# A change to a kernel

A Trainium2 kernel in raw Bass. Each change is traced through the code before it is run; then its result is given, and at the end why.

## The inputs

From the reference program:

~~~python
kernel_name = 'mk_flamingo_gated_d1_seqx_r8_8a0301'
~~~

The reference program's inputs, by name, type and shape:

~~~text
x: float32 [128, 64, 128]
ctx_1024: float32 [128, 64, 128]
g_xattn: float32 [1]
g_ffn: float32 [1]
L0_xattn_W_q: float32 [128, 128]
L0_xattn_b_q: float32 [128]
L0_xattn_W_k: float32 [128, 128]
L0_xattn_b_k: float32 [128]
L0_xattn_W_v: float32 [128, 128]
L0_xattn_b_v: float32 [128]
L0_xattn_W_o: float32 [128, 128]
L0_xattn_b_o: float32 [128]
L0_ffn_w_red: float32 [128, 16]
L0_ffn_wg: float32 [8, 16]
L0_ffn_W1: float32 [8, 128, 256]
L0_ffn_b1: float32 [8, 256]
L0_ffn_W2: float32 [8, 256, 128]
L0_ffn_b2: float32 [8, 128]
~~~

## The kernel

This version passes the check below. Parts that the changes do not touch are left out, as marked.

~~~python
from contextlib import ExitStack
import concourse.bass as bass
from concourse import mybir
ALU = mybir.AluOpType
ACT = mybir.ActivationFunctionType
F32 = mybir.dt.float32
BF16 = mybir.dt.bfloat16
U32 = mybir.dt.uint32
I32 = mybir.dt.int32
AX_X = mybir.AxisListType.X
P = 128
D = 128
H = 16
DK = D // H
S = 64
B = 128
N = B * S
CU = 4
CT = CU * P
NC = N // CT
NU = N // P
RT = 4
HI = H // RT
EPS = 1e-5
ISC = float(DK) ** -0.5
NE = 8
GD = 16
HID = 256
HH = HID // P
NT = (N + NE * (P - 1)) // P
RW = D + 16
NX = NE + 1
DX = D + NX
R_MEAN, R_RSTD, R_GATE, R_ID = DX - 1, DX, DX + 1, DX + 2
ROWS = N + P
NB = 16
LAG1, LAG2, LAGV, LAGO = 4, 10, 11, 12
GROUPS = [(0, 12), (12, 24), (24, 36), (36, 44), (44, 52), (52, 56), (56, 60), (60, 64)]
LAST, LISTED = len(GROUPS) - 1, 3
EARLY = GROUPS[LISTED][1]
T1 = (EARLY * P - NE * (P - 1)) // P
T2 = NT - T1
SLOTS = NU + LAGO
def route_slots(g):
    r = GROUPS[g][1]
    if g <= LISTED:
        return r + 12, r + 13, r + 14, r + 17, r + 18, r + 19
    if g < LAST - 1:
        return r + 11, r + 12, r + 12, r + 13, r + 14, r + 15
    return r + 11, r + 11, r + 11, r + 12, r + 12, r + 13
def gated_block(nc, x, ctx_in, g_xattn, g_ffn, W_q, b_q, W_k, b_k, W_v, b_v, W_o, b_o, w_red, wg, W1, b1, W2, b2, out):
    es = ExitStack()
    with es:
        def sb(name, shape, dt=F32):
            return es.enter_context(nc.sbuf_tensor(name, shape, dt))
        def pb(name, shape, dt=F32):
            return es.enter_context(nc.psum_tensor(name, shape, dt))
        def sem(name):
            return es.enter_context(nc.semaphore(name))
        x_t = x.rearrange("(t two) s d -> (two s) t d", two=2)
        c_t = ctx_in.rearrange("(t two) s d -> (two s) t d", two=2)
        out_rows = out.rearrange("b s d -> (b s) d")
        records = nc.dram_tensor("records", [NE * ROWS + P, RW], F32, kind="Internal").ap()
        b2_parts = nc.dram_tensor("b2_parts", [3, NE * D], BF16, kind="Internal").ap()
        ident = sb("ident", [P, P])
        wq, wk = sb("wq", [P, D]), sb("wk", [P, D])
        wv = sb("wv", [P, 2, S])
        wqp, wkp = sb("wqp", [P, D]), sb("wkp", [P, D])
        brow, browp = sb("brow", [1, 2, D]), sb("browp", [1, 2, D])
        one, warm = sb("one", [1, 1]), sb("warm", [1, 1])
        b16 = sb("b16", [P, 2])
        bvc, bvb = sb("bvc", [P, 1]), sb("bvb", [P, D])
        bo, tgbo = sb("bo", [P, D]), sb("tgbo", [P, D])
        gx, tg, gf, tgf = (sb(n, [P, 1]) for n in ("gx", "tg", "gf", "tgf"))
        wox = sb("wox", [P, DX])
        wt = sb("wt", [P, 2, P])
        clog = sb("clog", [P, NX])
        kz = sb("kz", [P, 48])
        usum = sb("usum", [P, 8])
        usel = sb("usel", [P, CU, 2, S], BF16)
        imask = sb("imask", [P, 2], BF16)
        par, bkp, upar = sb("par", [P, 2]), sb("bkp", [P, 2]), sb("upar", [P, CU, 2])
        mhalf = sb("mhalf", [P, CU])
        wred, wredT = sb("wred", [P, GD]), sb("wredT", [GD, P])
        wgs, wgn, wg2 = (sb(n, [NE, GD]) for n in ("wgs", "wgn", "wg2"))
        wgT = sb("wgT", [GD, NE])
        nrm = sb("nrm", [NE, 4])
        wmean = sb("wmean", [GD, 2])
        wc = sb("wc", [P, 32])
        w1 = sb("w1", [P, NE, HID])
        w2 = sb("w2", [P, NE, HH, D])
        w1l = sb("w1l", [P, NE, HID])
        bw = sb("bw", [P, 8])
        bhl = sb("bhl", [P, 3, 8], BF16)
        br = sb("br", [P, 2, 8])
        b2s = sb("b2s", [P, NE, D], BF16)
        pick = sb("pick", [P, P], BF16)
        tri, ones = sb("tri", [P, P], BF16), sb("ones", [P, P], BF16)
        XR = sb("XR", [P, NU, RW])
        X = XR[:, :, 0:D]
        XC = [sb(f"XC{i}", [P, CU, D]) for i in range(3)]
        C = [sb(f"C{i}", [P, CU, D]) for i in range(2)]
        st, mv = sb("st", [P, CU, 6]), [sb(f"mv{i}", [P, CU, 2]) for i in range(2)]
        ve, rstd = sb("ve", [P, CU]), sb("rstd", [P, CU])
        std = [sb(f"std{i}", [P, CU]) for i in range(3)]
        gsq = [sb(f"gsq{i}", [P, CU]) for i in range(2)]
        gve, dev2, bmean = sb("gve", [P, CU]), sb("dev2", [P, D]), sb("bmean", [P, 2])
        xn = sb("xn", [P, CU, D])
        xT = [sb(f"xT{i}", [P, CT]) for i in range(2)]
        cT, xwT = sb("cT", [P, CT]), sb("xwT", [P, P])
        Qf = sb("Qf", [P, CT])
        qb = [sb(f"qb{i}", [P, CT], BF16) for i in range(2)]
        kb = sb("kb", [P, CT], BF16)
        kT = [sb(f"kT{i}", [P, CU, 2, 2, S]) for i in range(3)]
        Kd = [sb(f"Kd{i}", [P, HI, CT], BF16) for i in range(2)]
        Qd = [sb(f"Qd{i}", [P, 2, CT]) for i in range(3)]
        V = [sb(f"V{i}", [P, CU, H, 32]) for i in range(3)]
        mx = [sb(f"mx{i}", [P, RT, P // RT]) for i in range(2)]
        mS = [sb(f"mS{i}", [P, P], BF16) for i in range(2)]
        MD = [sb(f"MD{i}", [P, 2, P], BF16) for i in range(2)]
        PT = [sb(f"PT{i}", [P, H, S]) for i in range(2)]
        rec = sb("rec", [P, P])
        OT = [sb(f"OT{i}", [P, P]) for i in range(2)]
        rank, ebase = sb("rank", [P, NE]), sb("ebase", [P, NE])
        base = [sb(f"base{i}", [P, NE]) for i in range(len(GROUPS))]
        oh = sb("oh", [P, NU, NE], BF16)
        pos = sb("pos", [P, NU], U32)
        gn = max(b - a for a, b in GROUPS)
        ex, ey, ky = (sb(n, [P, gn, NE]) for n in ("ex", "ey", "ky"))
        col = sb("col", [P, 6, gn])
        blank = sb("blank", [P, RW])
        eid, row = sb("eid", [P, NT], I32), sb("row", [P, NT], I32)
        tile_i, tile_no = sb("tile_i", [P, T1], I32), sb("tile_no", [P, T1])
        cmpt = sb("cmpt", [P, T1, NE])
        rowf, rsum = sb("rowf", [P, T1]), sb("rsum", [P, T1])
        tl = sb("tl", [P, 10, NE])
        ti = sb("ti", [P, 2, NE], I32)
        edge = sb("edge", [P, NE + 1])
        bpos = sb("bpos", [P, NE], I32)
        rr = [sb(f"rr{i}", [P, RW]) for i in range(NB)]
        fo = [sb(f"fo{i}", [P, D]) for i in range(NB)]
        fx = [sb(f"fx{i}", [P, D]) for i in range(2)]
        fxT = [sb(f"fxT{i}", [P, P]) for i in range(2)]
        w1s = [sb(f"w1s{i}", [P, HID]) for i in range(2)]
        fgT = [sb(f"fgT{i}", [P, HH, P]) for i in range(2)]
        sc = pb("sc", [P, RT, 512])
        pv = pb("pv", [P, 512])
        m0, m1, m2 = (pb(n, [P, 512]) for n in ("m0", "m1", "m2"))
        x_in = [sem(f"x_in{i}") for i in range(3)]
        c_in = [sem(f"c_in{i}") for i in range(2)]
        qk_in, w_in = sem("qk_in"), sem("w_in")
        we_in, bp_out, bs_in, w1_in, w1_ok = (sem(n) for n in ("we_in", "bp_out", "bs_in", "w1_in", "w1_ok"))
        ident_ok, const_ok, zero_v, zero_p = sem("ident_ok"), sem("const_ok"), sem("zero_v"), sem("zero_p")
        pstep, one_ok = sem("pstep"), sem("one_ok")
        kz_ok, perm_ok, brow_ok, bvb_ok, sel_ok = (sem(n) for n in ("kz_ok", "perm_ok", "brow_ok", "bvb_ok", "sel_ok"))
        bcol_ps, b16_ok, tg_ok, bvo_ps, tgbo_ok = (sem(n) for n in ("bcol_ps", "b16_ok", "tg_ok", "bvo_ps", "tgbo_ok"))
        nrm_ok, wgn_ok, wgn_ps, wsum_ok, wgT_ok, wc_ps, wc_ok = (
            sem(n) for n in ("nrm_ok", "wgn_ok", "wgn_ps", "wsum_ok", "wgT_ok", "wc_ps", "wc_ok"))
        bhl_ok = sem("bhl_ok")
        chain = sem("chain")
        st_ok, mv_ok, ve_ok, rstd_ok, xn_ok, xb_ok = (
            sem(n) for n in ("st_ok", "mv_ok", "ve_ok", "rstd_ok", "xn_ok", "xb_ok"))
        xT_ps, cT_ps, xT_sb, cT_sb = (sem(n) for n in ("xT_ps", "cT_ps", "xT_sb", "cT_sb"))
        q_ps, k_ps, v_ps = (sem(n) for n in ("q_ps", "k_ps", "v_ps"))
        qb_ok, qf_ok, kb_ok, kT_ok, v_ok = (sem(n) for n in ("qb_ok", "qf_ok", "kb_ok", "kT_ok", "v_ok"))
        kd_in = [sem(f"kd_in{i}") for i in range(2)]
        qd_in = [sem(f"qd_in{i}") for i in range(3)]
        md_ok = sem("md_ok")
        imask_ok, par_ok, bkp_ok = sem("imask_ok"), sem("par_ok"), sem("bkp_ok")
        s1_ps, mxa_ok, mx_ok, mT_ps, mS_ok, s2_ps, pt_ok = (sem(n) for n in ("s1_ps", "mxa_ok", "mx_ok", "mT_ps", "mS_ok", "s2_ps", "pt_ok"))
        pv_ps, rec_ok, ot_ok, x1_ok = (sem(n) for n in ("pv_ps", "rec_ok", "ot_ok", "x1_ok"))
        gsq_ok, gve_ok, g_pay, xw_ps, xwT_ok, xwt_ps, lgx_ok = (
            sem(n) for n in ("gsq_ok", "gve_ok", "g_pay", "xw_ps", "xwT_ok", "xwt_ps", "lgx_ok"))
        wt_ps, wt_ok, woc_ps, wox_ok, std_ok, peak_ok, lead_ok = (
            sem(n) for n in ("wt_ps", "wt_ok", "woc_ps", "wox_ok", "std_ok", "peak_ok", "lead_ok"))
        diff_ok, ex_ok, oh_ok, cnt_ps, cnt_rd, pos_ok, gate_ok = (
            sem(n) for n in ("diff_ok", "ex_ok", "oh_ok", "cnt_ps", "cnt_rd", "pos_ok", "gate_ok"))
        rec_out, rec_late, fill_out, blank_out = (sem(n) for n in ("rec_out", "rec_late", "fill_out", "blank_out"))
        eid_ok, row_ok, bpos_ok = sem("eid_ok"), sem("row_ok"), sem("bpos_ok")
        r_in = [sem(f"r_in{i}") for i in range(NB)]
        scat = [sem(f"scat{i}") for i in range(NB)]
        f_xn, f_tr, f_xT, f_h, f_w, f_gT, f_o, f_out = (
            sem(n) for n in ("f_xn", "f_tr", "f_xT", "f_h", "f_w", "f_gT", "f_o", "f_out"))
        NQK, NWI, NWE = 4, 9, 1 + NE
        def pv_turn(k):
            return k - LAGV + 1
        def block_of(t, b):
            return slice(32 * t, 32 * t + 32), slice(S * b, S * b + S)
        def tokens(n, b):
            u = n % CU
            return slice(P * u + S * b, P * u + S * b + S)
        peak_at, lead_at, pick_at, count_at, place_at, gate_at = (
            {route_slots(g)[i]: g for g in range(LAST)} for i in range(6))
        sends = {8: (0, 4), 9: (3, 1), 10: (3, 1), 11: (3, 1), 12: (3, 1), 13: (3, 1), 14: (3, 1), 15: (8, 0), 16: (4, 4),
                 17: (4, 4), 18: (1, 7)}
        last_count = m0[:, 2 * P:2 * P + (GROUPS[LAST][1] - GROUPS[LAST][0] + 1) * NE]
        def first_of_four(i):
            return (i if i < T1 else i - T1) % 4 == 0
        def four(i):
            return range(i, min(i + 4, T1 if i < T1 else NT))
        block = es.enter_context(nc.Block())
        @block.sync
        def _(sp):
            def load_x(c):
                sp.dma_start(XC[c % 3][:, :, :], x_t[:, CU * c:CU * c + CU]).then_inc(x_in[c % 3], 16)
            def load_c(c):
                sp.dma_start(C[c % 2][:, :, :], c_t[:, CU * c:CU * c + CU]).then_inc(c_in[c % 2], 16)
            load_x(0)
            load_c(0)
            load_x(1)
            for p in range(2):
                sp.dma_start(wv[:, p, :].rearrange("k (h d) -> k h d", d=DK),
                             W_v.rearrange("k (h p d) -> p k h d", p=2, d=DK)[p]).then_inc(w_in, 16)
            sp.dma_start(wox[:, 0:D], W_o).then_inc(w_in, 16)
            sp.dma_start(gx[:, :], g_xattn.rearrange("(o n) -> o n", o=1).to_broadcast([P, 1])).then_inc(w_in, 16)
            sp.dma_start(gf[:, :], g_ffn.rearrange("(o n) -> o n", o=1).to_broadcast([P, 1])).then_inc(w_in, 16)
            sp.dma_start(bvc[:, :], b_v.rearrange("(n o) -> n o", o=1)).then_inc(w_in, 16)
            sp.dma_start(bo[:, :], b_o.rearrange("(o n) -> o n", o=1).to_broadcast([P, D])).then_inc(w_in, 16)
            sp.dma_start(wred[:, :], w_red).then_inc(w_in, 16)
            sp.dma_start(wgs[:, :], wg).then_inc(w_in, 16)
            load_c(1)
            load_x(2)
            sp.dma_start(bw[:, :], b2.rearrange("e (a b) -> (e a) b", b=8)).then_inc(we_in, 16)
            def weights(s):
                for e in range(2 * s - 2, 2 * s):
                    if 1 <= s < 5:
                        sp.dma_start(w1[:, e], W1[e]).then_inc(w1_in, 16)
                        sp.dma_start(w1l[:, e], W1[e, D - 1:D, :].to_broadcast([P, HID])).then_inc(w1_in, 16)
                for e in range(2 * s - 10, 2 * s - 8):
                    if 5 <= s < 9:
                        sp.dma_start(w2[:, e], W2.rearrange("e (m p) c -> e p m c", m=HH)[e]).then_inc(we_in, 16)
                if s == 5:
                    sp.wait_ge(bhl_ok, 1)
                    for r in range(3):
                        sp.dma_start(b2_parts[r].rearrange("(p b) -> p b", b=8), bhl[:, r, :]).then_inc(bp_out, 16)
                if s == 7:
                    sp.wait_ge(bp_out, 16 * 3)
                    sp.wait_ge(const_ok, 1)
                    sp.dma_start(b2s[0:3, :, :].rearrange("p e c -> p (e c)"), b2_parts).then_inc(bs_in, 16)
                if s == 9:
                    sp.wait_ge(w1_ok, 2)
                    sp.dma_start(w1[D - 1:D, :, :], b1.rearrange("(o e) h -> o e h", o=1)).then_inc(bs_in, 16)
            def next_loads(s):
                if s + 2 < NC:
                    sp.wait_ge(cT_ps, s + 1)
                    load_c(s + 2)
                if s + 3 < NC:
                    sp.wait_ge(xn_ok, s + 1)
                    sp.wait_ge(xb_ok, s + 1)
                    load_x(s + 3)
            for s in range(NC):
                if s:
                    next_loads(s)
                sp.wait_ge(kb_ok, s + 1)
                if s < 2:
                    sp.wait_ge(zero_v, 2 * s + 1)
                else:
                    sp.wait_ge(s1_ps, CU * (s - 1))
                for i in range(HI):
                    sp.dma_start(Kd[s % 2][i::HI, i, :], kb[i::HI, :]).then_inc(kd_in[s % 2], 16)
                sp.wait_ge(qf_ok, s + 1)
                if s < 3:
                    sp.wait_ge(zero_v, (2, 4, 5)[s])
                else:
                    sp.wait_ge(s2_ps, CU * (s - 2))
                for i in range(HI):
                    sp.dma_start(Qd[s % 3][i::HI, i // 2, :], Qf[i::HI, :]).then_inc(qd_in[s % 3], 16)
                if s == 0:
                    next_loads(s)
                weights(s)
            row_of = {}
            def record(i):
                q = i % NB
                if i >= NB:
                    sp.wait_ge(scat[q], 16 * (i // NB))
                if first_of_four(i):
                    row_of.update(zip(four(i), nc.values_load_multi_w_load_instructions(
                        row[0:1, four(i).start:four(i).stop], (mybir.EngineType.SP,), min_val=0, max_val=NE * ROWS,
                        skip_runtime_bounds_check_because="a count of rows, cut at the blank block's first")[1]))
                sp.dma_start(rr[q][:, :], records[bass.ds(row_of.pop(i), P), :]).then_inc(r_in[q], 16)
            sp.wait_ge(row_ok, 1)
            sp.wait_ge(rec_out, 16 * EARLY)
            for i in range(T1):
                record(i)
                e = (i - NB) // 2
                if i == NB:
                    sp.wait_ge(bpos_ok, 1)
                if (i - NB) % 2 == 0 and 0 <= e < NE:
                    r = sp.value_load(bpos[0:1, e:e + 1], min_val=0, max_val=NE * ROWS)
                    sp.dma_start(records[bass.ds(r, P), :], blank[:, :]).then_inc(blank_out, 16)
            sp.wait_ge(fill_out, 16)
            sp.wait_ge(blank_out, 16 * NE)
            sp.wait_ge(rec_late, 16 * (NU - EARLY))
            sp.wait_ge(row_ok, 2)
            for i in range(T1, NT):
                record(i)
            for q in range(NB):
                sp.wait_ge(scat[q], 16 * ((NT - 1 - q) // NB + 1))
        @block.gpsimd
        def _(pool):
            nc.gpsimd.memset(one[:, :], 1.0).then_inc(one_ok, 1)
            nc.gpsimd.memset(mhalf[:, :], -0.5)
            nc.gpsimd.memset(ident[:, :], 0.0).then_inc(pstep, 1)
            pool.wait_ge(pstep, 1)
            nc.gpsimd.affine_select(out=ident[:, :], in_=ident[:, :], compare_op=ALU.not_equal, fill=1.0, base=0,
                                    pattern=[[-1, P]], channel_multiplier=1).then_inc(ident_ok, 1)
            def deviation(c):
                pool.wait_ge(ve_ok, c + 1)
                nc.gpsimd.tensor_tensor(rstd[:, :], ve[:, :], mhalf[:, :], ALU.pow).then_inc(rstd_ok, 1)
                if c < 2:
                    nc.gpsimd.tensor_copy(XR[:, CU * c:CU * c + CU, R_MEAN], mv[c % 2][:, :, 0])
                else:
                    nc.gpsimd.tensor_scalar(XR[:, CU * c:CU * c + CU, R_MEAN], mv[c % 2][:, :, 0], bmean[:, 1:2], None, ALU.add)
                pool.wait_ge(rstd_ok, c + 1)
                if c >= 3:
                    pool.wait_ge(lgx_ok, c - 2)
                nc.gpsimd.tensor_tensor(std[c % 3][:, :], ve[:, :], rstd[:, :], ALU.mult).then_inc(std_ok, 1)
            def with_bias(c):
                if c < 2:
                    pool.wait_ge(std_ok, 2)
                    nc.gpsimd.tensor_scalar(XR[:, CU * c:CU * c + CU, R_MEAN], XR[:, CU * c:CU * c + CU, R_MEAN], bmean[:, 1:2], None,
                                            ALU.add)
                nc.gpsimd.tensor_tensor(X[:, CU * c:CU * c + CU, :], XC[c % 3][:, :, :],
                                        tgbo[:, :].rearrange("p (o d) -> p o d", o=1).to_broadcast([P, CU, D]),
                                        ALU.add).then_inc(xb_ok, 1)
            def norm(c):
                deviation(c)
                pool.wait_ge(xT_ps, c)
                for u in range(CU):
                    i = nc.gpsimd.tensor_scalar(xn[:, u, :], XC[c % 3][:, u, :], mv[c % 2][:, u, 0:1], rstd[:, u:u + 1],
                                                ALU.subtract, ALU.mult)
                i.then_inc(xn_ok, 1)
                if c == 2:
                    with_bias(1)
                with_bias(c)
            def gate_norm(c):
                pool.wait_ge(gsq_ok, CU * c + CU)
                if c >= 1:
                    pool.wait_ge(g_pay, c)
                nc.gpsimd.tensor_scalar(gve[:, :], gsq[c % 2][:, :], 1.0 / D, EPS, ALU.mult, ALU.add).then_inc(gve_ok, 1)
                pool.wait_ge(gve_ok, c + 1)
                nc.gpsimd.tensor_tensor(XR[:, CU * c:CU * c + CU, R_RSTD], gve[:, :], mhalf[:, :], ALU.pow).then_inc(g_pay, 1)
            def fold_bias(half):
                pool.wait_ge(w1_in, 16 * 2 * NE)
                r = slice(NE // 2 * half, NE // 2 * half + NE // 2)
                nc.gpsimd.tensor_tensor(w1[:, r, :], w1[:, r, :], w1l[:, r, :], ALU.subtract).then_inc(w1_ok, 1)
            def send(first, last):
                for u in range(first, last):
                    for g in range(len(GROUPS)):
                        if u == GROUPS[g][0]:
                            pool.wait_ge(pos_ok, g + 1)
                            pool.wait_ge(gate_ok, g + 1)
                    nc.gpsimd.indirect_dma_start(out=records, out_offset=bass.IndirectOffsetOnAxis(ap=pos[:, u:u + 1], axis=0),
                                                 in_=XR[:, u, :], in_offset=None).then_inc(rec_out if u < EARLY else rec_late, 16)
            nc.gpsimd.memset(V[0][:, :, :, :], 0.0).then_inc(zero_p, 1)
            nc.gpsimd.memset(V[1][:, :, :, :], 0.0).then_inc(zero_p, 1)
            deviation(0)
            deviation(1)
            pool.wait_ge(nrm_ok, 1)
            nc.gpsimd.tensor_tensor(nrm[:, 1:2], nrm[:, 0:1], nrm[:, 3:4], ALU.pow).then_inc(nrm_ok, 1)
            nc.gpsimd.memset(V[2][:, :, :, :], 0.0).then_inc(zero_p, 1)
            pool.wait_ge(tgbo_ok, 1)
            with_bias(0)
            def constants():
                nc.gpsimd.memset(tri[:, :], 1.0)
                nc.gpsimd.memset(ones[:, :], 1.0)
                nc.gpsimd.memset(blank[:, :], 0.0)
                nc.gpsimd.memset(XR[:, :, R_ID + 1:RW], 0.0)
                nc.gpsimd.memset(b2s[:, :, :].bitcast(U32), 0)
                nc.gpsimd.memset(pick[:, :].bitcast(U32), 0)
                for e in range(NE):
                    nc.gpsimd.memset(rank[:, e:e + 1], float(NE - e))
                    nc.gpsimd.memset(ebase[:, e:e + 1], float(ROWS * e))
                nc.gpsimd.iota(tile_i[:, :], pattern=[[1, T1]], base=0, channel_multiplier=0)
                nc.gpsimd.iota(pos[:, :].bitcast(I32), pattern=[[P, NU]], base=0, channel_multiplier=1).then_inc(pstep, 1)
                pool.wait_ge(pstep, 2)
                nc.gpsimd.affine_select(out=tri[:, :], in_=tri[:, :], compare_op=ALU.is_gt, fill=0.0, base=0,
                                        pattern=[[1, P]], channel_multiplier=-1)
                nc.gpsimd.memset(pick[0:3, :], 1.0)
                nc.gpsimd.tensor_copy(tile_no[:, :], tile_i[:, :])
                nc.gpsimd.tensor_copy(XR[:, :, R_ID].bitcast(I32), pos[:, :].bitcast(I32))
                nc.gpsimd.memset(blank[:, R_ID:R_ID + 1].bitcast(I32), N).then_inc(const_ok, 1)
                pool.wait_ge(const_ok, 1)
                pool.dma_start(records[NE * ROWS:NE * ROWS + P, :], blank[:, :]).then_inc(fill_out, 16)
            def spread(c):
                pool.wait_ge(mS_ok, c + 1)
                if c == 0:
                    pool.wait_ge(imask_ok, 1)
                if c >= 2:
                    pool.wait_ge(s2_ps, CU * (c - 1))
                nc.gpsimd.tensor_tensor(MD[c % 2][:, :, :],
                                        mS[c % 2][:, :].rearrange("p (o t) -> p o t", o=1).to_broadcast([P, 2, P]),
                                        imask[:, :].rearrange("p (i o) -> p i o", o=1).to_broadcast([P, 2, P]),
                                        ALU.mult).then_inc(md_ok, 1)
            sent = 0
            for s in range(NC + 4):
                if 2 <= s < NC + 2:
                    spread(s - 2)
                before, behind = sends.get(s, (0, 0))
                if before:
                    send(sent, sent + before)
                if 2 <= s + 1 < NC:
                    norm(s + 1)
                if s == 2:
                    constants()
                if s >= 4:
                    gate_norm(s - 4)
                if 6 <= s < 8:
                    fold_bias(s - 6)
                send(sent + before, sent + before + behind)
                sent += before + behind
            for i in range(NT):
                q = i % NB
                if i == 6:
                    send(*GROUPS[LAST])
                pool.wait_ge(f_out, i + 1)
                nc.gpsimd.indirect_dma_start(
                    out=out_rows, out_offset=bass.IndirectOffsetOnAxis(ap=rr[q][:, R_ID:R_ID + 1].bitcast(U32), axis=0),
                    in_=fo[q][:, :], in_offset=None, bounds_check=N - 1, oob_is_err=False).then_inc(scat[q], 16)
        @block.scalar
        def _(act):
            act.dma_start(wk[:, :], W_k).then_inc(qk_in, 16)
            act.dma_start(wq[:, :], W_q).then_inc(qk_in, 16)
            for i, b_ in enumerate((b_q, b_k)):
                act.dma_start(brow[:, i, :], b_.rearrange("(o n) -> o n", o=1)).then_inc(qk_in, 16)
            act.wait_ge(one_ok, 1)
            nc.scalar.activation(warm[:, :], one[:, :], ACT.Copy)
            act.wait_ge(qk_in, 16 * NQK)
            def permuted(w, wp):
                nc.scalar.activation(wp[:, :].rearrange("p (t d i) -> p t d i", t=RT, d=DK),
                                     w[:, :].rearrange("p (t i d) -> p t d i", t=RT, d=DK), ACT.Copy).then_inc(perm_ok, 1)
            def permuted_biases():
                for i in range(2):
                    b_ = nc.scalar.activation(browp[:, i, :].rearrange("o (t d i) -> o t d i", t=RT, d=DK),
                                              brow[:, i, :].rearrange("o (t i d) -> o t d i", t=RT, d=DK), ACT.Copy)
                b_.then_inc(brow_ok, 1)
            permuted(wk, wkp)
            def bias_columns():
                act.wait_ge(bcol_ps, 1)
                nc.scalar.mul(b16[:, 0:1], m2[:, 0:1], ISC)
                nc.scalar.activation(b16[:, 1:2], m2[:, 1:2], ACT.Copy).then_inc(b16_ok, 1)
                act.wait_ge(b16_ok, 1)
                act.wait_ge(par_ok, 1)
                nc.scalar.activation(bkp[:, :], par[:, :], ACT.Copy, scale=b16[:, 1:2]).then_inc(bkp_ok, 1)
                act.wait_ge(bkp_ok, 1)
            def gate_exp(g):
                m = GROUPS[g][1] - GROUPS[g][0]
                act.wait_ge(diff_ok, g + 1)
                nc.scalar.activation(ey[:, 0:m, :], ex[:, 0:m, :], ACT.Exp).then_inc(ex_ok, 1)
            def gate_tanh(g):
                m = GROUPS[g][1] - GROUPS[g][0]
                act.wait_ge(diff_ok, g + 1)
                nc.scalar.activation(ey[:, 0:m, :], ex[:, 0:m, :], ACT.Tanh, scale=0.5).then_inc(ex_ok, 1)
            def squares(n):
                c, u = n // CU, n % CU
                act.wait_ge(x1_ok, n + 1)
                if n >= 1:
                    act.wait_ge(gsq_ok, n)
                if c >= 2 and u == 0:
                    act.wait_ge(g_pay, c - 1)
                nc.scalar.activation(dev2[:, :], X[:, n, :], ACT.Square, bias=XR[:, n, R_MEAN:R_MEAN + 1], scale=-1.0,
                                     accum_out=gsq[c % 2][:, u:u + 1]).then_inc(gsq_ok, 1)
            def reduced_weights():
                act.wait_ge(wgn_ps, 1)
                nc.scalar.activation(wredT[:, :], m2[0:GD, 0:P], ACT.Copy, accum_out=wmean[:, 0:1]).then_inc(wsum_ok, 1)
                act.wait_ge(wsum_ok, 1)
                nc.scalar.mul(wmean[:, 1:2], wmean[:, 0:1], -1.0 / D).then_inc(wsum_ok, 1)
                nc.scalar.activation(wgT[:, :], m2[0:GD, P:P + NE], ACT.Copy).then_inc(wgT_ok, 1)
                act.wait_ge(wsum_ok, 2)
                nc.scalar.activation(wredT[:, :], m2[0:GD, 0:P], ACT.Identity, bias=wmean[:, 1:2]).then_inc(wgT_ok, 1)
            def gate_weights_end():
                act.wait_ge(wc_ps, 1)
                nc.scalar.activation(wc[:, 0:NE], m2[:, 0:NE], ACT.Copy).then_inc(wc_ok, 1)
            def turned_weights():
                act.wait_ge(wt_ps, 1)
                nc.scalar.activation(wt[:, :, :].rearrange("p a c -> p (a c)"), pv[:, P:3 * P], ACT.Copy).then_inc(wt_ok, 1)
            def output_logits():
                act.wait_ge(woc_ps, 1)
                nc.scalar.activation(clog[:, :], pv[:, NX:2 * NX], ACT.Copy)
                nc.scalar.activation(wox[:, D:DX], pv[:, 0:NX], ACT.Copy).then_inc(wox_ok, 1)
            def turned_context(s):
                act.wait_ge(cT_ps, s + 1)
                if s >= 1:
                    act.wait_ge(v_ps, s)
                nc.scalar.activation(cT[:, :], m1[:, :], ACT.Copy).then_inc(cT_sb, 1)
            def keys(s):
                act.wait_ge(k_ps, s + 1)
                if s >= 1:
                    act.wait_ge(kd_in[(s - 1) % 2], 16 * HI * ((s - 1) // 2 + 1))
                nc.scalar.activation(kb[:, :], m1[:, :], ACT.Identity, bias=b16[:, 1:2]).then_inc(kb_ok, 1)
            def keys_turned(s):
                if s >= 3:
                    act.wait_ge(s2_ps, CU * (s - 2))
                for p in range(2):
                    i = nc.scalar.activation(kT[s % 3][:, :, :, p, :], m1[:, :].rearrange("r (u b k) -> r u b k", u=CU, b=2),
                                             ACT.Identity, bias=bkp[:, p:p + 1], scale=par[:, p:p + 1])
                i.then_inc(kT_ok, 1)
            def f_turned(k):
                act.wait_ge(f_tr, k + 1)
                if k >= 2:
                    act.wait_ge(f_h, k - 1)
                nc.scalar.activation(fxT[k % 2][:, :], sc[:, k % 2, 0:P], ACT.Copy).then_inc(f_xT, 1)
            def f_gelu(i):
                act.wait_ge(f_h, i + 1)
                if i >= 2:
                    act.wait_ge(f_o, i - 1)
                nc.scalar.activation(fgT[i % 2][:, :, :].rearrange("p m t -> p (m t)"), sc[:, 2 + i % 2, 0:HID],
                                     ACT.Gelu).then_inc(f_gT, 1)
            for k in range(SLOTS):
# ... lines 510 to 551 left out
                if j == 3 and s < NC:
                    act.wait_ge(v_ps, s + 1)
                    if s < 3:
                        act.wait_ge(zero_p, s + 1)
                    else:
                        act.wait_ge(pv_ps, pv_turn(CU * (s - 3) + CU - 1 + LAGV))
                    for p in range(2):
# ... lines 559 to 578 left out
                if k - LAGO - 1 >= 0:
                    squares(k - LAGO - 1)
                if k in gate_at:
                    gate_exp(gate_at[k])
                if k == SLOTS - 3:
                    nc.scalar.activation(warm[:, :], one[:, :], ACT.Gelu)
# ... lines 585 to 588 left out
            for k in range(2, NT + 1):
# ... lines 590 to 594 left out
                if k == 7:
                    gate_tanh(LAST)
        @block.vector
        def _(dve):
            vc = [0]
            def link(i):
                vc[0] += 1
                i.then_inc(chain, 1)
                dve.wait_ge(chain, vc[0])
# ... lines 604 to 617 left out
            def stat(n):
                c, u = n // CU, n % CU
                if u == 0:
                    dve.wait_ge(x_in[c % 3], 16 * (c // 3 + 1))
                if c >= 1:
                    dve.wait_ge(mv_ok, n - CU + 1)
                nc.vector.bn_stats(st[:, u, :], XC[c % 3][:, u, :]).then_inc(st_ok, 1)
# ... lines 625 to 636 left out
            def norm(c):
                dve.wait_ge(rstd_ok, c + 1)
                if c >= 1:
                    dve.wait_ge(xT_ps, c)
                for u in range(CU):
                    i = nc.vector.tensor_scalar(xn[:, u, :], XC[c % 3][:, u, :], mv[c % 2][:, u, 0:1], rstd[:, u:u + 1],
                                                ALU.subtract, ALU.mult)
                i.then_inc(xn_ok, 1)
# ... lines 645 to 660 left out
            def bias_row():
                dve.wait_ge(bvo_ps, 1)
                link(nc.vector.tensor_tensor(tgbo[:, :], m2[:, 128:128 + D], bo[:, :], ALU.add))
                dve.wait_ge(tg_ok, 1)
                link(nc.vector.tensor_scalar(tgbo[:, :], tgbo[:, :], tg[:, 0:1], None, ALU.mult))
                link(nc.vector.tensor_reduce(bmean[:, 0:1], tgbo[:, :], AX_X, ALU.add))
                nc.vector.tensor_scalar_mul(bmean[:, 1:2], bmean[:, 0:1], 1.0 / D).then_inc(tgbo_ok, 1)
# ... lines 668 to 680 left out
            def gate_weights():
                dve.wait_ge(nrm_ok, 2)
                link(nc.vector.tensor_scalar_max(nrm[:, 2:3], nrm[:, 1:2], 1e-4))
                link(nc.vector.reciprocal(nrm[:, 0:1], nrm[:, 2:3]))
                nc.vector.tensor_scalar(wgn[:, :], wgs[:, :], nrm[:, 0:1], None, ALU.mult).then_inc(wgn_ok, 1)
            def x_logits(c):
                dve.wait_ge(xwt_ps, c + 1)
                dve.wait_ge(mS_ok, c + 1)
                dve.wait_ge(std_ok, c + 1)
                nc.vector.tensor_tensor(XR[:, CU * c:CU * c + CU, D:D + NE],
                                        m2[:, 2 * P:3 * P].rearrange("p (u r) -> p u r", u=CU)[:, :, 0:NE],
                                        std[c % 3][:, :].rearrange("p (u o) -> p u o", o=1).to_broadcast([P, CU, NE]),
                                        ALU.mult).then_inc(lgx_ok, 1)
            def split_biases():
                dve.wait_ge(we_in, 16)
                link(nc.vector.tensor_copy(bhl[:, 0, :], bw[:, :]))
                link(nc.vector.tensor_tensor(br[:, 0, :], bw[:, :], bhl[:, 0, :], ALU.subtract))
                link(nc.vector.tensor_copy(bhl[:, 1, :], br[:, 0, :]))
                link(nc.vector.tensor_tensor(br[:, 1, :], br[:, 0, :], bhl[:, 1, :], ALU.subtract))
                nc.vector.tensor_copy(bhl[:, 2, :], br[:, 1, :]).then_inc(bhl_ok, 1)
            def wide(ap, m):
                return ap.rearrange("p (u o) -> p u o", o=1).to_broadcast([P, m, NE])
            def per_expert(ap, m):
                return ap.rearrange("p (o e) -> p o e", o=1).to_broadcast([P, m, NE])
            def route_peak(g):
                f, l = GROUPS[g]
                m = l - f
                e_, c_ = ex[:, 0:m, :], col[:, :, 0:m]
                dve.wait_ge(x1_ok, l)
                link(nc.vector.tensor_tensor(e_, XR[:, f:l, D:D + NE], per_expert(clog[:, 0:NE], m), ALU.add))
                nc.vector.tensor_reduce(c_[:, 0], e_, AX_X, ALU.max).then_inc(peak_ok, 1)
            def route_lead(g):
                m = GROUPS[g][1] - GROUPS[g][0]
                e_, k_, c_ = ex[:, 0:m, :], ky[:, 0:m, :], col[:, :, 0:m]
                dve.wait_ge(peak_ok, g + 1)
                link(nc.vector.tensor_tensor(e_, e_, wide(c_[:, 0], m), ALU.subtract))
                nc.vector.scalar_tensor_tensor(out=k_, in0=e_, scalar=0.0, in1=per_expert(rank[:, :], m), op0=ALU.is_equal,
                                               op1=ALU.mult).then_inc(lead_ok, 1)
            def route_pick(g):
                f, l = GROUPS[g]
                m = l - f
                k_, c_ = ky[:, 0:m, :], col[:, :, 0:m]
                dve.wait_ge(lead_ok, g + 1)
                link(nc.vector.tensor_reduce(c_[:, 1], k_, AX_X, ALU.max))
                nc.vector.tensor_tensor(oh[:, f:l, :], k_, wide(c_[:, 1], m), ALU.is_equal).then_inc(oh_ok, 1)
            def route_count(g, counts):
                m = GROUPS[g][1] - GROUPS[g][0]
                start = base[g - 1] if g else ebase
                dve.wait_ge(cnt_ps, g + 1)
                nc.vector.tensor_tensor(base[g][:, :], counts[:, m * NE:(m + 1) * NE], start[:, :], ALU.add)
                nc.vector.tensor_tensor(ky[:, 0:m, :], counts[:, 0:m * NE].rearrange("p (u e) -> p u e", e=NE),
                                        per_expert(start[:, :], m), ALU.add).then_inc(cnt_rd, 1)
            def route_place(g):
# ... lines 734 to 741 left out
                nc.vector.tensor_tensor(e_, e_, XR[:, f:l, R_RSTD:R_RSTD + 1].to_broadcast([P, m, NE]), ALU.mult).then_inc(diff_ok, 1)
            def route_gate(g):
                f, l = GROUPS[g]
                m = l - f
                c_ = col[:, :, 0:m]
                dve.wait_ge(ex_ok, g + 1)
                if g == LAST:
                    e_, k_ = ey[:, 0:m, :], ky[:, 0:m, :]
                    link(nc.vector.tensor_scalar(k_, e_, -1.0, 1.0, ALU.mult, ALU.add))
                    link(nc.vector.reciprocal(k_, k_))
                    link(nc.vector.scalar_tensor_tensor(out=e_, in0=e_, scalar=1.0, in1=k_, op0=ALU.add, op1=ALU.mult))
                link(nc.vector.tensor_reduce(c_[:, 3], ey[:, 0:m, :], AX_X, ALU.add))
                link(nc.vector.reciprocal(c_[:, 4], c_[:, 3]))
                nc.vector.tensor_scalar(XR[:, f:l, R_GATE], c_[:, 4], tgf[:, 0:1], None, ALU.mult).then_inc(gate_ok, 1)
            def running(a, b):
                w = 1
                while w < NE:
                    nc.vector.tensor_copy(tl[:, b, 0:w], tl[:, a, 0:w])
                    link(nc.vector.tensor_tensor(tl[:, b, w:NE], tl[:, a, w:NE], tl[:, a, 0:NE - w], ALU.add))
                    a, b, w = b, a, 2 * w
                return a
            def whole(ap, up):
                link(nc.vector.tensor_single_scalar(ti[:, 1, :], ap, 7, ALU.arith_shift_right))
                link(nc.vector.tensor_copy(tl[:, up, :], ti[:, 1, :]))
            def tile_experts(first, count, ends):
                cm = cmpt[:, 0:count, :]
                link(nc.vector.tensor_tensor(cm, ends.rearrange("p (o e) -> p o e", o=1).to_broadcast([P, count, NE]),
                                             tile_no[:, 0:count].rearrange("p (t o) -> p t o", o=1).to_broadcast([P, count, NE]),
                                             ALU.is_le))
                link(nc.vector.tensor_reduce(rsum[:, 0:count], cm, AX_X, ALU.add))
                nc.vector.tensor_scalar_min(eid[:, first:first + count], rsum[:, 0:count], float(NE - 1)).then_inc(eid_ok, 1)
            def tile_rows(first, count, jumps, shift):
                cm = cmpt[:, 0:count, :]
                link(nc.vector.tensor_tensor(cm, cm, jumps.rearrange("p (o e) -> p o e", o=1).to_broadcast([P, count, NE]),
                                             ALU.mult))
                link(nc.vector.tensor_scalar(rowf[:, 0:count], tile_no[:, 0:count], float(P), shift, ALU.mult, ALU.add))
                dve.wait_ge(eid_ok, 1 if first == 0 else 2)
                link(nc.vector.tensor_reduce(rsum[:, 0:count], cm, AX_X, ALU.add))
                link(nc.vector.tensor_tensor(rowf[:, 0:count], rowf[:, 0:count], rsum[:, 0:count], ALU.add))
                nc.vector.tensor_scalar_min(row[:, first:first + count], rowf[:, 0:count], float(NE * ROWS)).then_inc(row_ok, 1)
            def whole_tiles(part):
                if part == 0:
                    dve.wait_ge(const_ok, 1)
                    dve.wait_ge(cnt_rd, LISTED + 1)
                    link(nc.vector.tensor_tensor(ti[:, 0, :], base[LISTED][:, :], ebase[:, :], ALU.subtract))
                    whole(ti[:, 0, :], 0)
                if part == 1:
# ... lines 789 to 799 left out
            def rest_tiles(part):
                if part == 0:
                    link(nc.vector.tensor_tensor(ti[:, 0, :], base[LAST][:, :], ebase[:, :], ALU.subtract))
                    nc.vector.tensor_copy(bpos[:, :], base[LAST][:, :]).then_inc(bpos_ok, 1)
                    link(nc.vector.tensor_single_scalar(ti[:, 0, :], ti[:, 0, :], P - 1, ALU.add))
                if part == 1:
                    whole(ti[:, 0, :], 6)
                    link(nc.vector.tensor_tensor(tl[:, 6, :], tl[:, 6, :], tl[:, 5, :], ALU.subtract))
                if part == 2:
                    link(nc.vector.tensor_copy(tl[:, 7, :], tl[:, 6, :]))
                    link(nc.vector.tensor_tensor(tl[:, 9, 0:NE - 1], tl[:, 5, 1:NE], tl[:, 5, 0:NE - 1], ALU.subtract))
                    link(nc.vector.tensor_tensor(tl[:, 9, 0:NE - 1], tl[:, 9, 0:NE - 1], tl[:, 6, 0:NE - 1], ALU.subtract))
                if part == 3:
                    running(7, 8)
                if part == 4:
                    nc.vector.memset(tl[:, 9, NE - 1:NE], float(NE * ROWS))
                    link(nc.vector.tensor_scalar(tl[:, 9, 0:NE - 1], tl[:, 9, 0:NE - 1], float(P), float(ROWS), ALU.mult, ALU.add))
                    link(nc.vector.tensor_scalar(tl[:, 4, 0:1], tl[:, 5, 0:1], float(P), None, ALU.mult))
                if part == 5:
                    tile_experts(T1, T2, tl[:, 8, :])
                if part == 6:
                    tile_rows(T1, T2, tl[:, 9, :], tl[:, 4, 0:1])
            def f_norm(i):
                q, p = i % NB, i % 2
                dve.wait_ge(r_in[q], 16 * (i // NB) + 16)
                if i >= 2:
                    dve.wait_ge(f_tr, i - 1)
                nc.vector.tensor_scalar(fx[p][:, 0:D - 1], rr[q][:, 0:D - 1], rr[q][:, R_MEAN:R_MEAN + 1], rr[q][:, R_RSTD:R_RSTD + 1],
                                        ALU.subtract, ALU.mult).then_inc(f_xn, 1)
            e_of = {}
            def f_weights(i):
                if first_of_four(i):
                    dve.wait_ge(eid_ok, 1 if i < T1 else 2)
                    e_of.update(zip(four(i), nc.values_load_multi_w_load_instructions(
                        eid[0:1, four(i).start:four(i).stop], (mybir.EngineType.DVE,), min_val=0, max_val=NE - 1,
                        skip_runtime_bounds_check_because="a count of experts, cut at the last one")[1]))
                if i == 0:
                    dve.wait_ge(bs_in, 32)
                if i >= 2:
                    dve.wait_ge(f_h, i - 1)
                nc.vector.tensor_copy(w1s[i % 2][:, :], w1[:, bass.ds(e_of.pop(i), 1), :].rearrange("p o h -> p (o h)")
                                      ).then_inc(f_w, 1)
            for k in range(SLOTS):
                s, j = k // CU, k % CU
                n = k - LAG1
                if 0 <= n < NU:
                    c, u = n // CU, n % CU
                    dve.wait_ge(s1_ps, n + 1)
                    if c >= 2 and u == 0:
                        dve.wait_ge(mT_ps, c - 1)
                    for t, done in ((0, mxa_ok), (2, mx_ok)):
                        nc.vector.tensor_reduce(mx[c % 2][:, t:t + 2, HI * u:HI * u + HI],
                                                sc[:, t:t + 2, 0:256].rearrange("p t (i k) -> p t i k", i=HI),
                                                AX_X, ALU.max).then_inc(done, 1)
                n = k - LAGV
                if 0 <= n < NU:
                    dve.wait_ge(pv_ps, pv_turn(k))
                    nc.vector.reciprocal(rec[:, :], pv[:, P:2 * P]).then_inc(rec_ok, 1)
                n = k - LAGO
                if 0 <= n < NU:
                    dve.wait_ge(pv_ps, pv_turn(k))
                    dve.wait_ge(xb_ok, n // CU + 1)
                    dve.wait_ge(lgx_ok, n // CU + 1)
                    nc.vector.scalar_tensor_tensor(out=XR[:, n, 0:DX], in0=pv[:, 2 * P:2 * P + DX], scalar=tg[:, 0:1], in1=XR[:, n, 0:DX],
                                                   op0=ALU.mult, op1=ALU.add).then_inc(x1_ok, 1)
                n = k - LAGV
                if 0 <= n < NU:
                    dve.wait_ge(rec_ok, n + 1)
                    nc.vector.tensor_tensor(OT[n % 2][:, :], pv[:, 0:P], rec[:, :], ALU.mult).then_inc(ot_ok, 1)
                if j == 1 and 2 <= s < NC + 2:
                    x_logits(s - 2)
                if 2 * CU <= k + 6 < NU:
                    stat_sum(k + 6)
                if 2 * CU <= k + 7 < NU:
                    stat(k + 7)
                if k == 1:
                    gate_weights()
                    make_masks()
                if k == 2:
                    bias_row()
                if 5 <= k < 7:
                    i = nc.vector.memset(Qd[2][:, k - 5, :], 0.0)
                    if k == 6:
                        i.then_inc(zero_v, 1)
                if k == 10:
                    split_biases()
                if k in gate_at:
                    route_gate(gate_at[k])
                if k in peak_at:
                    route_peak(peak_at[k])
                if k in lead_at:
                    route_lead(lead_at[k])
                if k in pick_at:
                    route_pick(pick_at[k])
                if k in count_at:
                    route_count(count_at[k], m0)
                if k in place_at:
                    route_place(place_at[k])
                listed = route_slots(LISTED)[3]
                for part, at in enumerate((listed, listed + 1, listed + 5, listed + 6, listed + 7)):
                    if k == at:
                        whole_tiles(part)
                if k in (SLOTS - 4, SLOTS - 3):
                    f_weights(k - SLOTS + 4)
                if k >= SLOTS - 3:
                    f_norm(k - SLOTS + 3)
            def f_end(i):
                q = i % NB
                dve.wait_ge(f_o, i + 1)
                if i >= NB:
                    dve.wait_ge(scat[q], 16 * (i // NB))
                nc.vector.scalar_tensor_tensor(out=fo[q][:, :], in0=(m0, m1)[i % 2][:, 0:D], scalar=rr[q][:, R_GATE:R_GATE + 1],
                                               in1=rr[q][:, 0:D], op0=ALU.mult, op1=ALU.add).then_inc(f_out, 1)
            for k in range(2, NT + 2):
                if k == 6:
                    route_count(LAST, last_count)
                if k + 1 < NT:
                    f_norm(k + 1)
                if k == 2:
                    route_peak(LAST)
                    route_lead(LAST)
                if k == 3:
                    route_pick(LAST)
                if k == 7:
                    route_place(LAST)
                if k == 9:
                    route_gate(LAST)
                if 0 <= k - 10 < 7:
                    rest_tiles(k - 10)
                if k < NT:
                    f_weights(k)
                f_end(k - 2)
        @block.tensor
        def _(pe):
            def setup_attention():
                pe.wait_ge(brow_ok, 1)
                pe.wait_ge(pstep, 1)
                for g in range(2):
                    i = nc.tensor.matmul(m2[:, g:g + 1], browp[0:1, g, :], one[0:1, 0:1], start=True, stop=True)
                i.then_inc(bcol_ps, 1)
            def setup_out():
                pe.wait_ge(bvb_ok, 1)
                pe.wait_ge(b16_ok, 1)
                nc.tensor.matmul(m2[:, 128:128 + D], bvb[:, :], wox[:, 0:D], start=True, stop=True).then_inc(bvo_ps, 1)
            def setup_gate():
                pe.wait_ge(w_in, 16 * NWI)
                pe.wait_ge(tgbo_ok, 1)
                nc.tensor.transpose(m2[0:GD, 0:P], wred[:, :], ident[:, :])
                pe.wait_ge(wgn_ok, 1)
                nc.tensor.transpose(m2[0:GD, P:P + NE], wgn[:, :], ident[0:NE, 0:NE]).then_inc(wgn_ps, 1)
            def setup_turn():
                nc.tensor.transpose(pv[:, P:2 * P], wox[:, 0:D], ident[:, :])
                nc.tensor.transpose(pv[:, 2 * P:3 * P], tgbo[:, :], ident[:, :]).then_inc(wt_ps, 1)
            def setup_logits():
                pe.wait_ge(wt_ok, 1)
                pe.wait_ge(wc_ok, 1)
                for a in range(2):
                    i = nc.tensor.matmul(pv[:, NX * a:NX * a + NX], wt[:, a, :], wc[:, 0:NX], start=True, stop=True,
                                         skip_group_check=True)
                i.then_inc(woc_ps, 1)
            def setup_gate_end():
                pe.wait_ge(wgT_ok, 2)
                nc.tensor.matmul(m2[:, 0:NE], wredT[:, :], wgT[:, :], start=True, stop=True).then_inc(wc_ps, 1)
            def scores2(n):
                c, u = n // CU, n % CU
                for t in range(RT):
                    r = slice(32 * t, 32 * t + 32)
                    nc.tensor.matmul(sc[:, t, 256:512].rearrange("p (b i q) -> p i b q", b=2, i=2),
                                     usel[r, u, :, :].rearrange("r l k -> r (l k)"),
                                     MD[c % 2][r, :, :].rearrange("r i (b q) -> r i b q", b=2),
# ... lines 970 to 977 left out
            def scores1(n):
                c = n // CU
                for t in range(RT):
                    for b in range(2):
                        r, o = block_of(t, b)
                        m = nc.tensor.matmul(sc[o, t, 0:256].rearrange("p (i k) -> p i k", i=HI),
                                             qb[c % 2][r, tokens(n, b)], Kd[c % 2][r, :, tokens(n, b)],
                                             start=True, stop=True, skip_group_check=True)
                m.then_inc(s1_ps, 1)
# ... lines 987 to 996 left out
            def scores(k):
                n = k - LAG2
                if 0 <= n < NU:
# ... lines 1000 to 1004 left out
                    if n == 0:
                        pe.wait_ge(sel_ok, 1)
                        pe.wait_ge(wc_ok, 1)
                    else:
                        pe.wait_ge(pt_ok, n)
                    pe.wait_ge(mx_ok, min(k - LAG1, NU))
# ... lines 1011 to 1055 left out
            def x_logits(c):
                pe.wait_ge(xT_sb, c + 1)
                pe.wait_ge(wc_ok, 1)
                if c >= 1:
                    pe.wait_ge(lgx_ok, c)
                for u in range(CU):
                    i = nc.tensor.matmul(m2[32 * u:32 * u + 32, P:2 * P], wc[:, :], xT[c % 2][:, P * u:P * u + P],
                                         start=True, stop=True, skip_group_check=True)
                i.then_inc(xw_ps, 1)
            def context(s):
                pe.wait_ge(c_in[s % 2], 16 * (s // 2 + 1))
                if s >= 1:
                    pe.wait_ge(v_ok, s)
                for u in range(CU):
                    i = nc.tensor.transpose(m1[:, P * u:P * u + P], C[s % 2][:, u, :], ident[:, :])
                i.then_inc(cT_ps, 1)
            def keys(s):
                pe.wait_ge(cT_sb, s + 1)
                if s == 0:
                    pe.wait_ge(perm_ok, 1)
                nc.tensor.matmul(m1[:, :], wkp[:, :], cT[:, :], start=True, stop=True).then_inc(k_ps, 1)
            def f_rows(k):
                pe.wait_ge(f_xn, k + 1)
                nc.tensor.transpose(sc[:, k % 2, 0:P], fx[k % 2][:, :], ident[:, :]).then_inc(f_tr, 1)
# ... lines 1080 to 1157 left out
            def f_expert(k):
                e_of[k] = nc.values_load(eid[0:1, k:k + 1], (mybir.EngineType.PE,), min_val=0, max_val=NE - 1,
                                         skip_runtime_bounds_check_because="a count of experts, cut at the last one")
# ... lines 1161 to 1175 left out
            for k in range(2, NT + 2):
# ... lines 1177 to 1184 left out
                if k == 6:
                    pe.wait_ge(cnt_rd, LAST + 1)
                f_back(k - 2)
                if k == 5:
                    pe.wait_ge(f_out, 3)
                    count(LAST, last_count)
_INS = ["x", "ctx_1024", "g_xattn", "g_ffn", "L0_xattn_W_q", "L0_xattn_b_q", "L0_xattn_W_k", "L0_xattn_b_k",
        "L0_xattn_W_v", "L0_xattn_b_v", "L0_xattn_W_o", "L0_xattn_b_o", "L0_ffn_w_red", "L0_ffn_wg",
        "L0_ffn_W1", "L0_ffn_b1", "L0_ffn_W2", "L0_ffn_b2"]
def kernel(**inputs):
# ... lines 1195 to 1200 left out
    for name in _INS:
        a = _np.ascontiguousarray(inputs[name])
        arrays[f"in_{name}"] = a
        args.append(nc.dram_tensor(f"in_{name}", a.shape, _mybir.dt.from_np(a.dtype), kind="ExternalInput").ap())
    args.append(nc.dram_tensor("out_0", (B, S, D), F32, kind="ExternalOutput").ap())
    gated_block(nc, *args)
    r = _run(nc, [arrays], core_ids=[0])
    return r.results[0]["out_0"]
~~~

## The check

Each version is built for the chip and then run in the instruction-level simulator with its race detector on. The run must end, and the outputs must be finite and agree with the reference within bounds. A version can fail by a data race, a semaphore race, a deadlock, NaN or inf, wrong values, a read of memory that it has not written, or a refusal by the build. The simulator fills memory that was never written with NaN and refuses most reads of bytes that still belong to an earlier tile.

## Change 1, to the kernel above

~~~diff
--- before.py
+++ after.py
@@ -191,6 +191,7 @@
             return slice(P * u + S * b, P * u + S * b + S)
         peak_at, lead_at, pick_at, count_at, place_at, gate_at = (
             {route_slots(g)[i]: g for g in range(LAST)} for i in range(6))
+        gate_done_at = {k + (g < LAST - 1): g for k, g in gate_at.items()}
         sends = {8: (0, 4), 9: (3, 1), 10: (3, 1), 11: (3, 1), 12: (3, 1), 13: (3, 1), 14: (3, 1), 15: (8, 0), 16: (4, 4),
                  17: (4, 4), 18: (1, 7)}
         last_count = m0[:, 2 * P:2 * P + (GROUPS[LAST][1] - GROUPS[LAST][0] + 1) * NE]
@@ -330,8 +331,6 @@
                     i = nc.gpsimd.tensor_scalar(xn[:, u, :], XC[c % 3][:, u, :], mv[c % 2][:, u, 0:1], rstd[:, u:u + 1],
                                                 ALU.subtract, ALU.mult)
                 i.then_inc(xn_ok, 1)
-                if c == 2:
-                    with_bias(1)
                 with_bias(c)
             def gate_norm(c):
                 pool.wait_ge(gsq_ok, CU * c + CU)
@@ -361,6 +360,7 @@
             nc.gpsimd.memset(V[2][:, :, :, :], 0.0).then_inc(zero_p, 1)
             pool.wait_ge(tgbo_ok, 1)
             with_bias(0)
+            with_bias(1)
             def constants():
                 nc.gpsimd.memset(tri[:, :], 1.0)
                 nc.gpsimd.memset(ones[:, :], 1.0)
@@ -883,8 +883,8 @@
                         i.then_inc(zero_v, 1)
                 if k == 10:
                     split_biases()
-                if k in gate_at:
-                    route_gate(gate_at[k])
+                if k in gate_done_at:
+                    route_gate(gate_done_at[k])
                 if k in peak_at:
                     route_peak(peak_at[k])
                 if k in lead_at:
~~~

### Trace

1. The diff, hunk by hunk.
 - Adds the dict `gate_done_at`: the slots of `gate_at`, one later for g < 6.
 - Removes `with_bias(1)` from Pool's `norm(2)`. It touches XR chunk 1, XC[1], bmean, tgbo, std_ok and xb_ok.
 - Adds `with_bias(1)` straight after `with_bias(0)`.
 - DVE now calls `route_gate` from `gate_done_at`. It touches ex_ok, ey, col 3 and 4, R_GATE and gate_ok. ACT still uses `gate_at`.

2. Does the earlier `with_bias(1)` read anything unwritten? It needs XC[1], R_MEAN, bmean and tgbo. `deviation(1)` on Pool has already passed `pool.wait_ge(ve_ok, c + 1)`, which follows chunk 1's statistics and so its load. R_MEAN's copy precedes the std instruction on Pool, and `pool.wait_ge(std_ok, 2)` stands in `with_bias`. bmean and tgbo precede `pool.wait_ge(tgbo_ok, 1)`. The reads are covered.

3. Does an earlier xb_ok = 2 release XC[1] too soon? `next_loads(1)` waits for xn_ok 2 and xb_ok 2, then loads chunk 4 into XC[1]. DVE's `norm(1)` supplies xn_ok 2, after its own chunk 1 statistics, and Pool's read supplies xb_ok 2. Pool's xn_ok 3 cannot take that place, since Pool's `norm(2)` waits `xT_ps` 2. The printed readers of XC[1] are covered. xb_ok still rises only on Pool, in order 1, 2, 3.

4. Does chunk 4's earlier load expose mv[0] to an overwrite while Pool's `norm(2)` reads it? `stat_sum` is left out. For chunk 6 the load waits only for xn_ok 4, while `norm(4)` reads mv[0], so load timing never protected mv in the steady state. The hunk shows no fault here.

5. Slots, with GROUPS ends 12, 24, 36, 44, 52, 56, 60.
 - `gate_at`: 31, 43, 55, 63, 67, 71, 73.
 - `gate_done_at`: 32, 44, 56, 64, 68, 72, 73.
 - Peaks: 24, 36, 48, 56, 63, 67, 71.

 No keys collide, and the last, 73, is below SLOTS = 76. No gate is lost, and gate_ok still counts groups in order.

6. Could the later gate stall Pool for ever? At s = 8 Pool's `send(0, 4)` waits gate_ok 1, now at DVE slot 32. Before that gate DVE needs s1_ps 29 (chunk 7, whose norm ran in Pool's s = 6), xb_ok 6 and stats of chunk 9, whose load needs xn_ok 7 and xb_ok 7. All of those precede this send on Pool. The printed waits form no cycle.

7. What else did `route_gate` order? Its `dve.wait_ge(ex_ok, g + 1)` also told DVE that ACT had finished reading `ex`: `nc.scalar.activation(ey[:, 0:m, :], ex[:, 0:m, :], ACT.Exp).then_inc(ex_ok, 1)`. Groups share one `ex`. For g = 0 the gate is at 32 and the next peak at 36, so the wait still comes first. The same holds for 44 against 48, and 56 against 56, where the gate is printed first.

8. Group 3 against group 4. ACT runs `gate_exp(3)` at slot 63 and reads ex[:, 0:8, :]. DVE at slot 63 runs `route_peak(4)`: `link(nc.vector.tensor_tensor(e_, XR[:, f:l, D:D + NE], ...))` with e_ = ex[:, 0:8, :], the same bytes. The old slot 63 ran `route_gate(3)` first, waiting ex_ok 4. Now that wait is in slot 64.

9. Does another wait in DVE's slot 63 close it? `dve.wait_ge(x1_ok, l)` is x1_ok 52, DVE's own increment of that slot (n = 51). The others are s1_ps 60, pv_ps 53, xb_ok 13, lgx_ok 13 and DVE's own rec_ok. None names ex_ok. ACT's slot 63 does `squares(50)`, waiting x1_ok 51 from DVE slot 62, and then `gate_exp(3)` as one of its last items. PE's printed waits give no return path from that exponential to DVE's slot 63; part of `scores` is left out. The Trainium skill's overview says engines are parallel and synchronise only through semaphores, so slot numbers order nothing.

10. The pattern repeats: `gate_exp(4)` with `route_peak(5)` at 67, and `gate_exp(5)` with `route_peak(6)` at 71. Group 6 keeps its slot, and its gate at 73 precedes the last group's peak after the loop. ey itself is safe: exp(4) waits diff_ok 5 from slot 66, after gate(3) in 64.

11. Forecast: the bias move closes at std_ok and tgbo_ok. The gate move leaves ACT's read of `ex` and DVE's overwrite of it unordered, first at slot 63. Wrong gates could follow, but the race detector should meet the unordered pair first.

Verdict before the run: it fails with a data race (chance of passing: 5 in 100).

### Result

The version failed with a data race.

~~~text
RaceCondition: Single-core race (core 0)
WRITE(ex) without proper synchronization with prior op READ(ex) which is Activation instruction #358, but this WRITE is only synchronized with Activation instructions through #348.
Prior Instruction I-2855 : ACT Activation wait:S[diff_ok]>=4 out=[dt.float32@ey_set:[[96, 128], [1, 64]]] in=[dt.float32@ex_set:[[96, 128], [1, 64]], 0, 1, 0] func=ActivationFunctionType.Exp  update:S[ex_ok]++1
Current Instruction I-4601 : DVE TensorTensor wait:S[x1_ok]>=52 out=[dt.float32@ex_set:[[96, 128], [1, 64]]] in=[dt.float32@XR_set+6464:[[9216, 128], [144, 8], [1, 8]], dt.float32@clog_set:[[9, 128], [0, 8], [1, 8]]] op=AluOpType.add  update:S[chain]++1
~~~

## Trying a fix

Steps 7 and 8 found this fault. Activation #358, `gate_exp(3)`, reads 64 elements of `ex` after `diff_ok` 4; `route_peak(4)`, waiting only `x1_ok` 52, overwrites them. The peak needs the previous group's `ex_ok`, which also mends the pairs of step 10.

~~~diff
--- before.py
+++ after.py
@@ -708,4 +708,6 @@
                 e_, c_ = ex[:, 0:m, :], col[:, :, 0:m]
                 dve.wait_ge(x1_ok, l)
+                if g >= 1:
+                    dve.wait_ge(ex_ok, g)
                 link(nc.vector.tensor_tensor(e_, XR[:, f:l, D:D + NE], per_expert(clog[:, 0:NE], m), ALU.add))
                 nc.vector.tensor_reduce(c_[:, 0], e_, AX_X, ALU.max).then_inc(peak_ok, 1)
~~~

Each peak now follows the exponential that read `ex`, at slots 63, 67 and 71. The wait for `ex_ok` g stands where the original kernel's gate waited in those slots, so it adds no cycle, and the later gates remain. Before slots 68 and 72 DVE needs `g_pay` 13 and 14, which Pool gives before the sends that wait for those gates. The left-out lines and the earlier bias work after slot 63 are the remaining risk. Chance of passing: 92 in 100.

The patched version passed the check.

The run confirms that the wait closes the pair and that the check meets no further fault; it was not run on a chip. The patch cures: DVE again waits for the exponential at slots 63, 67 and 71, giving up that overlap but keeping the later gates. At the other peaks the gate has already waited. A second `ex` buffer, used by groups in turn, should also serve, but it was not run. The forecast's `g_pay` 13 and 14 rest on `route_place`'s left-out lines.

## Why change 1 failed

Before the change, `route_gate(3)` stood in slot 63 ahead of the peak, so its `ex_ok` wait also guarded `ex`. A buffer that is written again needs a semaphore wait, direct or through a chain of waits, that orders the write after its readers on other engines; the message shows this, and the Trainium skill's overview agrees that only semaphores order engines. A chip could be harmed too, since the exponential may read the next group's logits; not run.

The trace in hindsight. The forecast was right. Steps 7 to 9 decided it.

Step 4 rested on the left-out `stat_sum`, and step 9 on the partly left-out `scores`. Step 4 is also wrong that the load of chunk 6 waits only for `xn_ok` 4: `next_loads(3)` waits for `xb_ok` 4 too. Its point stands, since Pool gives both before `norm(4)`. The result settles step 9. The patched version keeps the bias move, which supports steps 2 to 4 for the check. Step 10's further pairs, at 67 and 71, are not in the message; the patched version orders both through the same wait in `route_peak`, though no run tested them alone.

To carry over. When a consumer is moved to a later slot, list every buffer its wait guards, including the producer's inputs that are reused, and compare the new slot with the next overwrite of each, for every group spacing.
